# A change to a kernel

A Trainium2 kernel in raw Bass. Each change is traced through the code before it is run; then its result is given, and at the end why.

## The inputs

From the reference program:

~~~python
kernel_name = 'mk_adaln_d1_jaxref_r4_8b40f5'
~~~

The reference program's inputs, by name, type and shape:

~~~text
L0_attn_x: float32 [4, 1024, 256]
L0_attn_Wq: float32 [256, 256]
L0_attn_bq: float32 [256]
L0_attn_Wk: float32 [256, 256]
L0_attn_bk: float32 [256]
L0_attn_Wv: float32 [256, 256]
L0_attn_bv: float32 [256]
L0_ffn_gate_w: float32 [256, 8]
L0_ffn_dense_1_w: float32 [8, 1024, 256]
L0_ffn_dense_1_b: float32 [8, 1024]
L0_ffn_dense_2_w: float32 [8, 256, 512]
L0_ffn_dense_2_b: float32 [8, 256]
L0_c: float32 [4, 256]
L0_wmod: float32 [256, 1536]
~~~

## The kernel

This version passes the check below. Parts that the changes do not touch are left out, as marked.

~~~python
import math
from contextlib import ExitStack
import numpy as np
import concourse.bass as bass
from concourse import mybir
ALU = mybir.AluOpType
ACT = mybir.ActivationFunctionType
F32 = mybir.dt.float32
BF16 = mybir.dt.bfloat16
FP16 = mybir.dt.float16
I32 = mybir.dt.int32
U32 = mybir.dt.uint32
AX_X = mybir.AxisListType.X
P = 128
BATCH, SEQ, D = 4, 1024, 256
TOKENS = BATCH * SEQ
KD = D // P
# ... lines 18 to 20 left out
BLK = 512
NBLK = TOKENS // BLK
TPB = BLK // P
TILES = TOKENS // P
PAIRS = TOKENS * TOP_K
PCOLS = PAIRS // P
SUB = 2
# ... lines 28 to 31 left out
OUT_ROWS = TOKENS + SUB * P
EPS_UNIT, EPS_LN = 1e-8, 1e-5
ALPHA, LIMIT = 1.702, 9.0
KEY, VAL, QRY = 0, 1, 2
SX, SW, SH = 8.0, 64.0, 16.0
SUP = SX * SW
# ... lines 38 to 41 left out
HI, LO = 0, 1
SPLIT = ((HI, HI), (LO, HI), (HI, LO))
WCH = 1024
RE, IM = 0, 1
def psum_plan():
    items = []
    for t in range(-1, NBLK + 2):
        if t + 1 < NBLK:
            items += [("z", t + 1, i) for i in range(6)] + [("ny", t + 1, 0)]
        if 0 <= t < NBLK:
# ... lines 52 to 57 stand in the diff
def adaln_moe_kernel(nc, x, wqkv, bqkv, gate_w, w1, b1, w2, b2, c_t, wmod, dft, idft, ident, tri, iota, out):
    place, order = psum_plan()
    ROT = 4
    h_scratch = nc.dram_tensor("h_scratch", (TOKENS, ROW), I32).ap()
    mod_tab = nc.dram_tensor("mod_tab", (BATCH, 4, D), I32).ap()
    x_blk = x.rearrange("(t j p) d -> t p j d", p=P, j=TPB)
    out_blk = out[0:TOKENS, :].rearrange("(t j p) d -> t p j d", p=P, j=TPB)
    hs_blk = h_scratch[:, 0:D].rearrange("(t j p) d -> t p j d", p=P, j=TPB)
    hs_gb = h_scratch[:, D:2 * D].rearrange("(b j p) d -> b p j d", p=P, b=BATCH)
    hs_pw = h_scratch[:, 2 * D:ROW].rearrange("(t p) d -> p t d", p=P)
    with ExitStack() as ctx:
        def sb(name, shape, dt=F32):
            return ctx.enter_context(nc.sbuf_tensor(name, shape, dt))
        def sem(name):
            return ctx.enter_context(nc.semaphore(name))
        def sems(name, n):
            return [sem(f"{name}{i}") for i in range(n)]
        w1_sb = sb("w1_sb", [P, 2, EXPERTS * KD * 2 * HID], FP16)
# ... lines 76 to 83 stand in the diff
            cursor[0] += n
            assert cursor[0] <= REGION, cursor
            return region[:, cursor[0] - n:cursor[0]]
        XS = 4
        x_sb = carve(XS * TPB * D).rearrange("p (s j d) -> p s j d", s=XS, j=TPB)
        n_sb = carve(TPB * D).rearrange("p (j d) -> p j d", j=TPB)
        h_t = carve(KD * BLK).rearrange("p (k n) -> p k n", k=KD)
        z_flat = carve(2 * 6 * BLK)
        z = z_flat.rearrange("p (s c r n) -> p s c r n", s=2, c=3, r=2)
        sq = carve(6 * BLK).rearrange("p (c r n) -> p c r n", c=3, r=2)
        m_flat = carve(2 * 3 * BLK)
        mag = m_flat.rearrange("p (s c n) -> p s c n", s=2, c=3)
        den = carve(BLK)
        rec = carve(BLK)
        uk = carve(2 * BLK).rearrange("p (r n) -> p r n", r=2)
        p_flat = carve(4 * BLK)
        prod = p_flat.rearrange("p (a r n) -> p a r n", a=2, r=2)
        s_flat = carve(4 * BLK)
        s_run = s_flat.rearrange("p (s r n) -> p s r n", s=2, r=2)
        x2 = carve(TPB * D).rearrange("p (j d) -> p j d", j=TPB)
        h2_parts = carve(TPB * D).bitcast(FP16).rearrange("p (j a d) -> p j a d", j=TPB, a=2)
        h2_rows = h2_parts.rearrange("p j a d -> p (j a d)").bitcast(I32).rearrange("p (j d) -> p j d", j=TPB)
        mod_bc = carve(BATCH * 3 * D).rearrange("p (b m d) -> p b m d", b=BATCH, m=3)
# ... lines 107 to 110 left out
        gate_h = carve(KD * EXPERTS).bitcast(FP16).rearrange("p (a k e) -> p a k e", a=2, k=KD)
        tri_sb = carve(2 * P).rearrange("p (a n) -> p a n", a=2)
        bias_f = carve(9)
        sca_t = carve(4 * BATCH).rearrange("p (w k b) -> p w k b", w=2, k=KD)
# ... lines 115 to 181 left out
        ps = ctx.enter_context(nc.psum_tensor("ps", [P, 8, 512], F32))
        TP, OUT, ROT0 = 0, 2, 4
        def rot(item):
            return ps[:, ROT0 + place[item] % ROT, :]
        c_in, sca_in, wmod_in, wraw_in, bq_in, ident_in, const_in, bias_in, mod_out, mod_in = (sem(n) for n in (
            "c_in sca_in wmod_in wraw_in bq_in ident_in const_in bias_in mod_out mod_in").split())
        x_in = sems("x_in", XS)
        x2_out, h2_out = sem("x2_out"), sem("h2_out")
        (sig_done, silu_done, sca_mm, sca_copied, sca_ready, pe_setup, act_setup, mod_mm, mod_copied, mod_ready, ga_ready,
         ln1_stats, ln1_agg, ln1_var, ln1_std, ln1_rstd, n_ready, tp_done, ht_ready, z_mm, z_ready, sq_ready,
         mag_ready, root_ready, eps_ready, den_ready, all_ready, rec_ready, rkv_ready, rq_ready, uk_ready,
         prod_ready, scan_ready, uq_ready, x1_ready, g_ready, nymm, ny_read, ny_absd, ny_rec, ny_unitd, ny_kvd,
         pre_mm, tot_read, ny_sum, ny_done, row_mm, row_ready, idft_done, x2_ready, ln2_stats,
         ln2_agg, ln2_var, ln2_std, ln2_rstd, h2_mid, h2_ready, tp2_done, h2t_ready, gate_mm, gate_ready) = (
            sem(n) for n in (
                "sig_done silu_done sca_mm sca_copied sca_ready pe_setup act_setup mod_mm mod_copied mod_ready ga_ready "
                "ln1_stats ln1_agg ln1_var ln1_std ln1_rstd n_ready tp_done ht_ready z_mm z_ready sq_ready "
                "mag_ready root_ready eps_ready den_ready all_ready rec_ready rkv_ready rq_ready uk_ready "
                "prod_ready scan_ready uq_ready x1_ready g_ready nymm ny_read ny_absd ny_rec ny_unitd ny_kvd "
                "pre_mm tot_read ny_sum ny_done row_mm row_ready idft_done x2_ready ln2_stats "
                "ln2_agg ln2_var ln2_std ln2_rstd h2_mid h2_ready tp2_done h2t_ready gate_mm gate_ready").split())
# ... lines 203 to 212 stand in the diff
            "pw_set pw_ready gb_out pw_out spare_out").split())
        (up_g, up_v, gs_ready, gs_clip, v_ready, h_ready, hid_ready, down_done,
         y_ready, b1_ready) = (sem(n) for n in (
            "up_g up_v gs_ready gs_clip v_ready h_ready hid_ready down_done "
            "y_ready b1_ready").split())
        block = ctx.enter_context(nc.Block())
        def bank_free(e, item):
            n = place[item] - ROT
# ... lines 221 to 240 stand in the diff
            return [w2_sb[:, a, (n - W1_CHUNKS) * WCH:(n - W1_CHUNKS + 1) * WCH] for a in (HI, LO)]
        @block.sync
        def _(sp):
            sp.dma_start(wraw, wqkv).then_inc(wraw_in, 16)
            sp.dma_start(wmod_sb[:, :, 0:2 * D], wmod[:, :, 0:2 * D]).then_inc(sca_in, 16)
            sp.dma_start(x_sb[:, 0], x_blk[0]).then_inc(x_in[0], 16)
# ... lines 247 to 265 stand in the diff
                    load_weights(sp, n)
                sp.wait_ge(h2_lo, t + 1)
                sp.dma_start(hs_blk[t], h2_rows).then_inc(h2_out, 16)
            sp.wait_ge(gate_ready, NBLK)
            sp.wait_ge(x2_out, 16 * NBLK)
            sp.wait_ge(h2_out, 16 * NBLK)
            sp.wait_ge(tp2_done, KD * NBLK)
            sp.wait_ge(idft_done, NBLK)
            sp.dma_start(iota_all, iota).then_inc(iota_in, 16)
            for e in range(EXPERTS):
                if 2 * NBLK + 2 + e < W_CHUNKS:
                    load_weights(sp, 2 * NBLK + 2 + e)
            sp.dma_start(b1_t.rearrange("p e a q -> p (e a q)"), b1).then_inc(bias_in, 16)
            sp.dma_start(b2_bc, b2.partition_broadcast(P)).then_inc(bias_in, 16)
            sp.wait_ge(pw_ready, 1)
            sp.dma_start(hs_pw, pw_row.rearrange("p t a -> p (t a)").bitcast(I32).rearrange("p (t a) -> p t a", a=4)
                         ).then_inc(pw_out, 16)
            sp.wait_ge(gb_out, 16 * BATCH)
            sp.wait_ge(spare_out, 16)
            sp.wait_ge(pw_out, 16)
            for t in range(MOE_TILES):
                sp.wait_ge(gathered[t % XG], 16 * SUB * (t // XG + 1))
                if t >= 2:
                    sp.wait_ge(up_v, 2 * (t - 1))
                for u in range(SUB):
                    sp.dma_start_transpose(xg_t[:, t % 2, :, u * P:(u + 1) * P], xg[:, t % XG, u, 0:2 * D]
                                           ).then_inc(xgt[t % 2], 16)
            for i in range(2):
                sp.wait_ge(scattered[i], 16 * SUB * ((MOE_TILES + 1 - i) // 2))
        @block.tensor
        def _(pe):
            def transform_weights():
                pe.wait_ge(wraw_in, 32)
                for c in range(3):
                    for kd in range(KD):
                        for ke in range(KD):
# ... lines 302 to 307 stand in the diff
                        lhs = dft_sb[:, ke, r * P:(r + 1) * P] if r < 2 else alt_rep
                        mm = pe.matmul(ps[:, 6, 3 * r:3 * r + 3], lhs, bq_sb[:, ke, :],
                                       start=(ke == 0), stop=(ke == KD - 1))
                mm.then_inc(pe_setup, 1)
            def scale_columns():
                pe.wait_ge(sca_in, 16)
                pe.wait_ge(silu_done, 1)
                for w in range(2):
                    for kd in range(KD):
                        for ke in range(KD):
                            at = w * D + kd * P
                            mm = pe.matmul(ps[:, 7, (w * KD + kd) * BATCH:(w * KD + kd + 1) * BATCH],
                                           wmod_sb[:, ke, at:at + P], c_silu[:, ke, :],
                                           start=(ke == 0), stop=(ke == KD - 1))
                mm.then_inc(sca_mm, 1)
            def modulation_rows():
                pe.wait_ge(wmod_in, 16)
                for half in range(2):
                    for ke in range(KD):
                        mm = pe.matmul(ps[0:BATCH, OUT + half, :], c_silu[:, ke, :],
# ... lines 328 to 330 left out
            def transpose_rows(src, t, done):
                for k in range(KD):
                    for j in range(TPB):
                        mm = pe.transpose(ps[:, TP + k, j * P:(j + 1) * P], src[:, j, k * P:(k + 1) * P],
                                          ident_sb[:])
                    mm.then_inc(done, 1)
            def project(t):
                pe.wait_ge(n_ready, TPB * (t + 1))
                if t == 0:
                    pe.wait_ge(ident_in, 16)
                    pe.wait_ge(act_setup, 7)
                    pe.wait_ge(sca_copied, 1)
                if t >= 1:
                    pe.wait_ge(ht_ready, KD * t)
                if t >= 4:
                    pe.wait_ge(h2t_ready, KD * (t - 3))
                transpose_rows(n_sb, t, tp_done)
                pe.wait_ge(ht_ready, KD * (t + 1))
                for i in range(6):
                    c, r = i // 2, i % 2
                    bank_free(pe, ("z", t, i))
                    for k in range(KD):
                        mm = pe.matmul(rot(("z", t, i)), w_spec[:, c, k, r * P:(r + 1) * P], h_t[:, k, :],
                                       start=(k == 0), stop=(k == KD - 1))
                    mm.then_inc(z_mm, 1)
                bank_free(pe, ("ny", t, 0))
                for j in range(TPB):
                    for k in range(KD):
                        mm = pe.matmul(rot(("ny", t, 0))[:, 3 * j:3 * j + 3], h_t[:, k, j * P:(j + 1) * P],
                                       w_spec[:, :, k, 2 * P], start=(k == 0), stop=(k == KD - 1))
                mm.then_inc(nymm, 1)
            def nyquist_sums(t):
# ... lines 363 to 365 left out
                bank_free(pe, ("pre", t, 0))
                pe.matmul(rot(("pre", t, 0))[:, 0:TPB], tri_sb[:, 0, :], ny_kv, start=True, stop=True)
                pe.matmul(rot(("pre", t, 0))[:, TPB:2 * TPB], tri_sb[:, 1, :], ny_kv, start=True,
                          stop=True).then_inc(pre_mm, 1)
            def gate_rows(t):
                pe.wait_ge(h2_lo, t + 1)
                pe.wait_ge(ht_ready, KD * min(t + 4, NBLK))
                for k in range(KD):
                    bank = ps[:, TP + k, :].bitcast(FP16)
                    for a in (HI, LO):
                        for j in range(TPB):
                            mm = pe.transpose(bank[:, a * BLK + j * P:a * BLK + (j + 1) * P],
                                              h2_parts[:, j, a, k * P:(k + 1) * P], ident_h[:])
                    mm.then_inc(tp2_done, 1)
            def gate(t):
                pe.wait_ge(h2t_ready, KD * (t + 1))
                bank_free(pe, ("gate", t, 0))
                for j in range(TPB):
                    n = 0
                    for k in range(KD):
                        cols = h_t[:, k, :].bitcast(FP16)
                        for xa, wa in SPLIT:
                            mm = pe.matmul(rot(("gate", t, 0))[:, j * EXPERTS:(j + 1) * EXPERTS],
                                           cols[:, xa * BLK + j * P:xa * BLK + (j + 1) * P], gate_h[:, wa, k, :],
# ... lines 390 to 395 stand in the diff
                for j in range(TPB):
                    mm = pe.transpose(rot(("row", t, 0))[0:1, j * P:(j + 1) * P], ny_g[:, j:j + 1], ident_sb[:])
                mm.then_inc(row_mm, 1)
            def inverse(t):
                pe.wait_ge(row_ready, t + 1)
# ... lines 401 to 406 left out
                for j in range(TPB):
                    for r in range(2):
                        mm = pe.matmul(ps[:, OUT + j // 2, (j % 2) * D:(j % 2 + 1) * D],
# ... lines 410 to 416 stand in the diff
                    project(t + 1)
                if t == -1:
                    modulation_rows()
                if t >= 2:
                    gate_rows(t - 2)
                if 0 <= t < NBLK:
# ... lines 423 to 428 stand in the diff
            pe.wait_ge(cast_done, 1)
            pe.matmul(ps[:, 0, :], tri_b[:, 0, :], onehot_b, start=True, stop=True)
            pe.matmul(ps[:, 1, :], tri_b[:, 1, :], onehot_b, start=True, stop=True).then_inc(rank_mm, 1)
            for c in range(PCOLS):
                g = c // GRP % 2
                pe.wait_ge(hi_made, c + 1)
                pe.matmul(ps[:, 2, 0:SLOT_COLS], lo_hot[:, g, c % GRP, :], hi_hot[:, g, c % GRP, :],
                          start=(c == 0), stop=(c == PCOLS - 1)).then_inc(perm_mm, 1)
            YB, GV = 2, 4
            def up(t, s, e, rows):
                pe.wait_ge(xgt[s], 16 * SUB * rows)
                for half in range(2):
                    for a, freed, done in ((0, gs_ready, up_g), (1, v_ready, up_v)):
                        if not isinstance(t, int) or t >= 1:
                            pe.wait_ge(freed, 2 * t + half - 1)
                        for f in (2 * half, 2 * half + 1):
                            n = 0
                            for k in range(KD):
                                for wa in (HI, LO):
                                    w = w1_sb[:, wa, bass.ds(e * (KD * 2 * HID) + (k * 2 + a) * HID + f * P, P)]
                                    for xa in (HI, LO)[:2 - wa]:
                                        mm = pe.matmul(ps[:, GV + 2 * half + a, (f % 2) * MT:(f % 2 + 1) * MT], w,
# ... lines 451 to 454 left out
            def down(t, s, e):
# ... lines 456 to 458 left out
                for u in range(SUB):
                    n = 0
                    for k in range(KF):
                        for wa in (HI, LO):
                            w = w2_sb[:, wa, bass.ds(e * (KF * D) + k * D, D)]
                            for xa in (HI, LO)[:2 - wa]:
                                mm = pe.matmul(ps[:, YB + s, u * D:(u + 1) * D], hid[:, s, xa, k, u * P:(u + 1) * P], w,
# ... lines 466 to 471 left out
            def six_turns(n):
                e = experts(n)
                for m in range(XG):
                    t = XG * n + m
                    up(t + 1, (m + 1) % 2, e[m + 1], 3 * n + (m + 1) // 2 + 1)
# ... lines 477 to 483 stand in the diff
            six_turns(0)
            with pe.Fori(1, SIX) as n:
                six_turns(n)
# ... lines 487 to 494 left out
        def _(act):
            nc.scalar.dma_start(c_sb, c_t).then_inc(c_in, 16)
            nc.scalar.dma_start(dft_sb, dft[:, :, 0:NF]).then_inc(wraw_in, 16)
            nc.scalar.dma_start(ident_sb[:], ident).then_inc(ident_in, 16)
            nc.scalar.dma_start(alt_rep, tri[:, 3, :]).then_inc(bq_in, 16)
            nc.scalar.dma_start(bq_sb, bqkv).then_inc(bq_in, 16)
            nc.scalar.dma_start(idft_sb, idft).then_inc(const_in, 16)
            nc.scalar.dma_start(gate_sb, gate_w).then_inc(const_in, 16)
            nc.scalar.dma_start(tri_sb, tri[:, 0:2, :]).then_inc(const_in, 16)
# ... lines 504 to 517 stand in the diff
                for half in range(2):
                    act.wait_ge(mod_mm, half + 1)
                    nc.scalar.activation(mod_rows[:, 2 * half:2 * half + 2, :],
                                         ps[0:BATCH, OUT + half, :].rearrange("b (m d) -> b m d", m=2),
                                         ACT.Copy).then_inc(mod_copied, 1)
# ... lines 523 to 525 left out
            def spectra(t):
# ... lines 527 to 529 left out
                for k in range(KD):
# ... lines 531 to 535 left out
                    nc.scalar.activation(h_t[:, k, :], ps[:, TP + k, :], ACT.Identity,
                                         bias=sca_t[:, 0, k, b:b + 1],
                                         scale=sca_t[:, 1, k, b:b + 1]).then_inc(ht_ready, 1)
            def evacuate(t):
# ... lines 540 to 544 left out
                for i in range(6):
                    c, r = i // 2, i % 2
                    act.wait_ge(z_mm, 6 * t + i + 1)
                    nc.scalar.activation(z[:, t % 2, c, r, :], rot(("z", t, i)), ACT.Identity,
# ... lines 549 to 558 left out
            def roots(t):
                act.wait_ge(mag_ready, t + 1)
                nc.scalar.activation(mag[:, t % 2], mag[:, t % 2], ACT.Sqrt).then_inc(root_ready, 1)
            def gate_rows(t):
                for k in range(KD):
# ... lines 564 to 566 left out
                    nc.scalar.activation(h_t[:, k, :].bitcast(FP16), ps[:, TP + k, :].bitcast(FP16),
                                         ACT.Copy).then_inc(h2t_ready, 1)
            def gate(t):
                act.wait_ge(gate_mm, t + 1)
                nc.scalar.activation(gates[:, t * TPB:(t + 1) * TPB, :],
                                     rot(("gate", t, 0))[:, 0:TPB * EXPERTS].rearrange("p (j e) -> p j e", j=TPB),
                                     ACT.Copy, scale=1.0 / (SX * SW)).then_inc(gate_ready, 1)
            def split_rows(t):
                act.wait_ge(h2_ready, TPB * (t + 1))
                if t == 0:
                    act.wait_ge(mod_out, 16)
                if t >= 1:
                    act.wait_ge(h2_out, 16 * t)
                    act.wait_ge(tp2_done, KD * t)
# ... lines 581 to 592 stand in the diff
                nc.scalar.activation(prod[0:1, 0, IM, :], rot(("row", t, 0))[0:1, :], ACT.Copy).then_inc(row_ready, 1)
            weights_in()
            project(1)
            for t in range(-1, NBLK + 2):
# ... lines 597 to 600 left out
                    gate_rows(t - 2)
                if t + 1 < NBLK:
                    squares(t + 1)
                if t == -1:
# ... lines 605 to 626 stand in the diff
            def gate_half(t, e):
                for half in range(2):
                    act.wait_ge(up_g, 2 * t + half + 1)
                    if half == 0 and (not isinstance(t, int) or t >= 1):
                        act.wait_ge(h_ready, t)
                    for f in range(2):
                        ins = nc.scalar.activation(gs[:, 2 * half + f, :], ps[:, 4 + 2 * half, f * MT:(f + 1) * MT],
                                                   ACT.Gelu_apprx_sigmoid, scale=1.0 / SUP,
                                                   bias=b1_t[:, bass.ds(e, 1), 0, 2 * half + f])
                    ins.then_inc(gs_ready, 1)
            def high(t, s):
# ... lines 638 to 640 left out
                nc.scalar.activation(hid[:, s, HI], vv[:, s], ACT.Copy, scale=SH / SUP).then_inc(hid_hi, 1)
# ... lines 642 to 665 left out
        def _(dve):
            V = nc.vector
            dve.wait_ge(sig_done, 1)
            V.tensor_tensor(c_silu, c_sb, c_sig, ALU.mult).then_inc(silu_done, 1)
            dve.wait_ge(silu_done, 1)
            def gate_parts():
# ... lines 672 to 681 stand in the diff
                V.tensor_scalar(sca_t[:, 1], sca_t[:, 1], 1.0, None, ALU.add).then_inc(sca_ready, 1)
            def modulation():
                dve.wait_ge(mod_copied, 2)
                g = mod_rows[:, 0::3, :]
                V.tensor_scalar(mod_tmp, g, 0.0, 2.0, ALU.is_ge, ALU.mult).then_inc(mod_ready, 1)
                dve.wait_ge(mod_ready, 1)
                V.scalar_tensor_tensor(out=g, in0=g, scalar=-1.0, in1=g, op0=ALU.mult,
                                       op1=ALU.max).then_inc(mod_ready, 1)
                V.tensor_scalar(mod_rows[:, 2, :], mod_rows[:, 2, :], 1.0, SX, ALU.add, ALU.mult).then_inc(mod_ready, 1)
                V.tensor_scalar(mod_rows[:, 1, :], mod_rows[:, 1, :], SX, None, ALU.mult).then_inc(mod_ready, 1)
# ... lines 692 to 694 left out
                V.scalar_tensor_tensor(out=g, in0=mod_tmp, scalar=-1.0, in1=g, op0=ALU.add,
                                       op1=ALU.mult).then_inc(mod_ready, 1)
            def moments(src, w, t, s_stats, s_agg, s_var, mvt, sd):
# ... lines 698 to 703 left out
                V.tensor_scalar(sd, mvt[:, :, 1], EPS_LN, None, ALU.add).then_inc(s_var, 1)
# ... lines 705 to 707 left out
            def ln1_rows(t):
                dve.wait_ge(ln1_std, t + 1)
                V.reciprocal(rstd[:, t % 2, :], rstd[:, t % 2, :]).then_inc(ln1_rstd, 1)
                dve.wait_ge(ln1_rstd, t + 1)
                if t >= 1:
                    dve.wait_ge(tp_done, KD * t)
                for j in range(TPB):
                    V.tensor_scalar(n_sb[:, j, :], x_sb[:, t % XS, j, :], mv1[:, t % 2, j, 0:1],
                                    rstd[:, t % 2, j:j + 1], ALU.subtract, ALU.mult).then_inc(n_ready, 1)
            def nyquist_units(t):
                dve.wait_ge(nymm, t + 1)
                V.tensor_tensor(ny, rot(("ny", t, 0))[:, 0:3 * TPB].rearrange("p (j c) -> p j c", j=TPB),
                                bias_f[:, 6:9].unsqueeze(1).to_broadcast([P, TPB, 3]), ALU.add).then_inc(ny_read, 1)
                dve.wait_ge(ny_read, t + 1)
                V.scalar_tensor_tensor(out=ny_abs, in0=ny, scalar=-1.0, in1=ny, op0=ALU.mult,
                                       op1=ALU.max).then_inc(ny_absd, 1)
                dve.wait_ge(ny_absd, 2 * t + 1)
                V.tensor_scalar(ny_abs, ny_abs, EPS_UNIT, None, ALU.add).then_inc(ny_absd, 1)
# ... lines 726 to 728 left out
                V.tensor_tensor(ny_unit, ny, ny_abs, ALU.mult).then_inc(ny_unitd, 1)
                dve.wait_ge(ny_unitd, t + 1)
                V.tensor_tensor(ny_kv, ny_unit[:, :, KEY], ny_unit[:, :, VAL], ALU.mult).then_inc(ny_kvd, 1)
            def nyquist_apply(t):
# ... lines 733 to 737 left out
                V.tensor_copy(ny_pre, rot(("pre", t, 0))[:, 0:TPB]).then_inc(ny_sum, 1)
                dve.wait_ge(tot_read, 2 * t + 1)
                s = t % 2
                V.tensor_tensor_scan(ny_tot[:, s, 1:TPB + 1], rot(("pre", t, 0))[:, TPB:2 * TPB],
                                     ny_unit[:, :, QRY], ny_tot[:, s, 0:1], ALU.add, ALU.bypass).then_inc(tot_read, 1)
                dve.wait_ge(tot_read, 2 * t + 2)
                dve.wait_ge(ny_sum, 2 * t + 1)
                V.tensor_tensor(ny_pre, ny_pre, ny_tot[:, s, 0:TPB], ALU.add).then_inc(ny_sum, 1)
                dve.wait_ge(ny_sum, 2 * t + 2)
                V.tensor_tensor(ny_g, ny_pre, ny_unit[:, :, QRY], ALU.mult).then_inc(ny_done, 1)
# ... lines 748 to 762 stand in the diff
                V.tensor_tensor(z[:, s, QRY], z[:, s, QRY], mag[:, s, QRY, :].unsqueeze(1).to_broadcast([P, 2, BLK]),
                                ALU.mult).then_inc(uq_ready, 1)
                V.tensor_tensor(uk, z[:, s, KEY], mag[:, s, KEY, :].unsqueeze(1).to_broadcast([P, 2, BLK]),
                                ALU.mult).then_inc(uk_ready, 1)
# ... lines 767 to 769 left out
                for a in range(2):
                    V.tensor_tensor(prod[:, a], z[:, s, VAL], uk[:, a, :].unsqueeze(1).to_broadcast([P, 2, BLK]),
                                    ALU.mult).then_inc(prod_ready, 1)
# ... lines 773 to 776 left out
                V.tensor_tensor_scan(s_run[:, s, RE, :], prod[:, 0, RE, :], prod[:, 1, IM, :],
                                     0.0 if first else s_run[:, 1 - s, RE, BLK - 1:BLK],
                                     ALU.add, ALU.subtract).then_inc(scan_ready, 1)
                V.tensor_tensor_scan(s_run[:, s, IM, :], prod[:, 0, IM, :], prod[:, 1, RE, :],
                                     0.0 if first else s_run[:, 1 - s, IM, BLK - 1:BLK],
                                     ALU.add, ALU.add).then_inc(scan_ready, 1)
            def unbind(t):
                dve.wait_ge(x1_ready, 2 * (t + 1))
                V.tensor_tensor(prod[:, 0, RE, :], prod[:, 0, RE, :], prod[:, 1, IM, :], ALU.add).then_inc(g_ready, 1)
                V.tensor_tensor(prod[:, 0, IM, :], prod[:, 1, RE, :], prod[:, 0, IM, :], ALU.subtract).then_inc(g_ready, 1)
            def magnitudes(t):
                dve.wait_ge(sq_ready, 3 * (t + 1))
                V.tensor_tensor(mag[:, t % 2], sq[:, :, RE, :], sq[:, :, IM, :], ALU.add).then_inc(mag_ready, 1)
# ... lines 790 to 800 stand in the diff
                    dve.wait_ge(h2_lo, t)
                V.tensor_tensor(x2, ps[:, OUT:OUT + 2, :].rearrange("p a (j d) -> p (a j) d", d=D),
                                x_sb[:, t % XS], ALU.add).then_inc(x2_ready, 1)
                dve.wait_ge(x2_ready, t + 1)
                moments(x2, 1, t, ln2_stats, ln2_agg, ln2_var, mv[:, 1], rstd[:, 2, :])
            def ln2_rows(t):
# ... lines 807 to 810 left out
                for j in range(TPB):
                    V.scalar_tensor_tensor(out=x2[:, j, :], in0=x2[:, j, :], scalar=mv[:, 1, j, 0:1],
                                           in1=mod_bc[:, b, 2, :], op0=ALU.subtract, op1=ALU.mult).then_inc(h2_mid, 1)
                dve.wait_ge(ln2_rstd, t + 1)
                for j in range(TPB):
                    dve.wait_ge(h2_mid, TPB * t + j + 1)
# ... lines 817 to 824 stand in the diff
                if 0 <= t < NBLK:
                    nyquist_units(t)
                    bind(t)
# ... lines 828 to 836 left out
                if t == -1:
                    ln1_rows(1)
                    modulation()
                    magnitudes(0)
                if t >= 0 and t + 2 < NBLK:
                    ln1_rows(t + 2)
                if t >= 1:
# ... lines 844 to 852 stand in the diff
                steps[0] += 1
                ins.then_inc(route, 1)
                dve.wait_ge(route, steps[0])
            dve.wait_ge(gate_ready, NBLK)
# ... lines 857 to 859 left out
            dve.wait_ge(iota_in, 16)
# ... lines 861 to 864 left out
            V.tensor_tensor(pw_tmp[:, 0, :], best[:, :, 1], best[:, :, 0], ALU.subtract).then_inc(w_sub, 1)
# ... lines 866 to 870 left out
            step(V.tensor_tensor(onehot, pick[:].unsqueeze(2).to_broadcast([P, PCOLS, EXPERTS]),
                                 iota_sb[:, 0:EXPERTS].unsqueeze(1).to_broadcast([P, PCOLS, EXPERTS]), ALU.is_equal))
# ... lines 873 to 877 left out
            step(V.tensor_scalar(pw_tmp[:, 0, :], pw_tmp[:, 1, :], 1.0, None, ALU.add))
            step(V.reciprocal(pw_row[:, :, 0], pw_tmp[:, 0, :]))
            step(V.tensor_tensor(pw_tmp[:, 1, :], pw_row[:, :, 0], pw_tmp[:, 1, :], ALU.mult))
            V.tensor_tensor(pw_row[:, :, 1], pw_tmp[:, 1, :], pw_row[:, :, 0], ALU.subtract).then_inc(pw_ready, 1)
# ... lines 882 to 910 left out
            for c in range(PCOLS):
# ... lines 912 to 917 left out
                V.tensor_scalar(hi_hot[:, g, c % GRP, :], iota_sb[:, 0:SLOT_COLS], slot_hl[:, 1, c:c + 1],
                                pair_no[:, c:c + 1], ALU.is_equal, ALU.mult).then_inc(hi_made, 1)
# ... lines 920 to 928 left out
            V.scalar_tensor_tensor(out=te_word, in0=sixes[:, 1:SIX + 2, 0], scalar=float(8 ** XG), in1=words,
                                   op0=ALU.mult, op1=ALU.add).then_inc(tiles_ready, 1)
# ... lines 931 to 938 left out
            V.tensor_scalar(gather_idx, perm[:, 1, :], -1.0, 0.0, ALU.add, ALU.max).then_inc(tiles_ready, 1)
# ... lines 940 to 943 left out
            V.scalar_tensor_tensor(out=scatter_idx, in0=perm[:, 1, :], scalar=-1.0, in1=perm[:, 2, :],
                                   op0=ALU.add, op1=ALU.add).then_inc(tiles_ready, 1)
            dve.wait_ge(tiles_ready, 3)
            dve.wait_ge(bias_in, 16 * 2)
            V.tensor_scalar(b1_t[:, :, 1, :], b1_t[:, :, 1, :], 1.0, SUP, ALU.add, ALU.mult).then_inc(b1_ready, 1)
# ... lines 949 to 951 left out
            def hidden(t, s, e):
# ... lines 953 to 963 left out
                V.scalar_tensor_tensor(out=vv[:, s], in0=vv[:, s], scalar=(1.0 - LIMIT) * SUP, in1=gs,
                                       op0=ALU.max, op1=ALU.mult).then_inc(h_ready, 1)
            def low(t, s):
                dve.wait_ge(hid_hi, t + 1)
                V.scalar_tensor_tensor(out=hid[:, s, LO], in0=vv[:, s], scalar=SH / SUP, in1=hid[:, s, HI],
                                       op0=ALU.mult, op1=ALU.subtract).then_inc(hid_ready, 1)
            def rows_out(t, s, q, e, free):
                for u in range(SUB):
                    V.tensor_scalar(pw_now[:, s, u:u + 1], weights[:, q, u, 1:2], second[:, bass.ds(SUB * t + u, 1)],
                                    weights[:, q, u, 0:1], ALU.mult, ALU.add).then_inc(pw_set, 1)
# ... lines 974 to 976 left out
                for u in range(SUB):
                    V.scalar_tensor_tensor(out=y_sb[:, s, u, :], in0=ps[:, 2 + s, u * D:(u + 1) * D],
                                           scalar=1.0 / (SH * SW), in1=b2_bc[:, bass.ds(e * D, D)],
                                           op0=ALU.mult, op1=ALU.add).then_inc(y_mid, 1)
                for u in range(SUB):
                    dve.wait_ge(pw_set, SUB * t + u + 1)
                    dve.wait_ge(y_mid, SUB * t + u + 1)
                    V.scalar_tensor_tensor(out=y_sb[:, s, u, :], in0=y_sb[:, s, u, :], scalar=pw_now[:, s, u:u + 1],
                                           in1=gains[:, q, u, :], op0=ALU.mult, op1=ALU.mult).then_inc(y_ready, 1)
# ... lines 986 to 1006 left out
                turn(t + m, m, m, e[m + 1], e[m], 16 * SUB * ((t + m) // 2))
            rows_out(t + 2, 0, 2, e[2], 16 * SUB * ((t + 2) // 2))
        @block.gpsimd
# ... lines 1010 to 1023 stand in the diff
                    for r in range(2):
                        ins = G.tensor_tensor(prod[:, a, r, :], s_run[:, s, a, :], z[:, s, QRY, r, :], ALU.mult)
                    ins.then_inc(x1_ready, 1)
                if s == 0:
                    if b == 0:
                        pool.wait_ge(const_in, 48)
                        pool.wait_ge(mod_in, 16)
                    if b >= 2:
                        pool.wait_ge(idft_done, 2 * (b - 1))
# ... lines 1033 to 1039 stand in the diff
                at = SUB * t + u
                if t >= XG:
                    pool.wait_ge(xgt[t % 2], 16 * SUB * ((t - XG) // 2 + 1))
                    pool.wait_ge(y_ready, at - XG * SUB + 1)
                G.indirect_dma_start(out=xg_rows[:, t % XG, u, :], out_offset=None, in_=h_scratch,
                                     in_offset=bass.IndirectOffsetOnAxis(ap=gather_idx[:, at:at + 1], axis=0)
                                     ).then_inc(gathered[t % XG], 16)
            def scatter(t, u):
                at = SUB * t + u
                pool.wait_ge(y_ready, at + 1)
                if u == 0 and t >= 1:
                    pool.wait_ge(scattered[1 - t % 2], 16 * SUB * ((t + 1) // 2))
                G.indirect_dma_start(out=out,
                                     out_offset=bass.IndirectOffsetOnAxis(ap=scatter_idx[:, at:at + 1], axis=0),
                                     in_=y_sb[:, t % 2, u, :], in_offset=None, compute_op=ALU.add
# ... lines 1055 to 1057 left out
            pool.wait_ge(gb_out, 16 * BATCH)
            pool.wait_ge(spare_out, 16)
# ... lines 1060 to 1119 left out
~~~

## The check

Each version is built for the chip and then run in the instruction-level simulator with its race detector on. The run must end, and the outputs must be finite and agree with the reference within bounds. A version can fail by a data race, a semaphore race, a deadlock, NaN or inf, wrong values, a read of memory that it has not written, or a refusal by the build. The simulator fills memory that was never written with NaN and refuses most reads of bytes that still belong to an earlier tile. The race detector takes semaphore waits and drains, with what follows from them, as order. Queue order serves between TensorE's matmuls and transposes, except in the row-tile case below; on another engine it does not order a compute instruction's write after an earlier compute instruction's read, whatever the distance. It also counts as data races, when nothing orders them, two engines on one PSUM bank and 32-partition quadrant, reads included; two matmuls from different row tiles of one tiling mode into one bank and quadrant; and two Pool instructions in which different Q7 cores both read or both write the same 16 partitions, the cores being counted from each operand's start partition. A wait on an engine's compute instruction covers its earlier compute instructions. Most reads of SBUF or PSUM bytes last written under another tensor's name are refused, padding included.

## Change 1, to the kernel above

~~~diff
--- before.py
+++ after.py
@@ -52,6 +52,8 @@
             items.append(("pre", t, 0))
         if t >= 2:
             items.append(("gate", t - 2, 0))
+        if 1 <= t <= NBLK:
+            items += [("lo", t - 1, i) for i in range(4)]
         if 0 <= t < NBLK:
             items.append(("row", t, 0))
     return {item: n for n, item in enumerate(items)}, items
@@ -76,8 +78,11 @@
         w_stage = sb("w_stage", [P, 2, WCH])
         ident_sb = sb("ident_sb", [P, P])
         ident_h = sb("ident_h", [P, P], FP16)
+        ident_sw = sb("ident_sw", [P, P])
+        ident_neg = sb("ident_neg", [P, P], FP16)
+        gb_bc = sb("gb_bc", [P, 2, D])
         gates = sb("gates", [P, TILES, EXPERTS])
-        REGION = 33296
+        REGION = 33616
         region = sb("region", [P, REGION])
         cursor = [0]
         def carve(n):
@@ -203,10 +208,10 @@
         (route, cast_done, rank_mm, w_exp, hi_made, perm_mm, tiles_ready, w_sub) = (
             sem(n) for n in "route cast_done rank_mm w_exp hi_made perm_mm tiles_ready w_sub".split())
         w_in = sems("w_in", 2)
-        iota_in = sem("iota_in")
+        iota_in, gb_in = sem("iota_in"), sem("gb_in")
         w_lo = sems("w_lo", 2)
-        w_scaled, w_hi, gate_split, h2_hi, h2_lo, hid_hi, y_mid = (sem(n) for n in (
-            "w_scaled w_hi gate_split h2_hi h2_lo hid_hi y_mid").split())
+        lo_mm, w_scaled, w_hi, gate_split, h2_hi, h2_lo, hid_hi, y_mid = (sem(n) for n in (
+            "lo_mm w_scaled w_hi gate_split h2_hi h2_lo hid_hi y_mid").split())
         gathered = sems("gathered", XG)
         xgt, scattered = sems("xgt", 2), sems("scattered", 2)
         pw_set, pw_ready, gb_out, pw_out, spare_out = (sem(n) for n in (
@@ -221,20 +226,18 @@
             if n >= 0:
                 kind, t, i = order[n]
                 s, v = {"z": (z_ready, 6 * t + i + 1), "ny": (ny_read, t + 1), "pre": (ny_sum, 2 * t + 2),
-                        "gate": (gate_ready, t + 1), "row": (row_ready, t + 1)}[kind]
+                        "gate": (gate_ready, t + 1), "lo": (w_lo[i // 2 % 2], 2 * t + i % 2 + 1), "row": (row_ready, t + 1)}[kind]
                 e.wait_ge(s, v)
         W1_CHUNKS = EXPERTS * KD * 2 * HID // WCH
         W_CHUNKS = W1_CHUNKS + EXPERTS * KF * D // WCH
         def load_weights(sp, n):
             if n >= 2:
-                sp.wait_ge(w_lo[n % 2], n // 2)
+                sp.wait_ge(w_lo[n % 2], low_count(n - 2))
             src = w1[:, n * WCH:(n + 1) * WCH] if n < W1_CHUNKS else w2[:, (n - W1_CHUNKS) * WCH:
                                                                          (n - W1_CHUNKS + 1) * WCH]
             sp.dma_start(w_stage[:, n % 2, :], src).then_inc(w_in[n % 2], 16)
-        def scaled_first(n):
-            return n % 2 == 0 or n >= 2 * NBLK
-        def high_count(n):
-            return n + 1 if n >= 2 * NBLK else n + 2 if n % 2 == 0 else n
+        def low_count(n):
+            return 2 * (n // 2 + 1) if n < 2 * NBLK else NBLK + n // 2 + 1
         def parts_of(n):
             if n < W1_CHUNKS:
                 return [w1_sb[:, a, n * WCH:(n + 1) * WCH] for a in (HI, LO)]
@@ -247,19 +250,26 @@
             sp.dma_start(wmod_sb[:, :, 2 * D:6 * D], wmod[:, :, 2 * D:6 * D]).then_inc(wmod_in, 16)
             for t in range(1, XS):
                 sp.dma_start(x_sb[:, t], x_blk[t]).then_inc(x_in[t], 16)
-            sp.dma_start(out[TOKENS:OUT_ROWS, :], x[0:OUT_ROWS - TOKENS, :]).then_inc(spare_out, 16)
             for n in range(2):
                 load_weights(sp, n)
             sp.wait_ge(mod_ready, 6)
             sp.dma_start(mod_tab, mod_rows.bitcast(I32)).then_inc(mod_out, 16)
             sp.wait_ge(mod_out, 16)
             sp.dma_start(mod_bc.bitcast(I32), mod_tab[:, 0:3, :].partition_broadcast(P)).then_inc(mod_in, 16)
+            sp.dma_start(gb_bc[:].bitcast(I32), mod_tab[0:2, 3, :].partition_broadcast(P)).then_inc(gb_in, 16)
             for t in range(NBLK):
                 sp.wait_ge(x2_ready, t + 1)
                 sp.dma_start(out_blk[t], x2).then_inc(x2_out, 16)
-                if t < BATCH:
-                    gain = mod_tab[t, 3, :].partition_broadcast(P).unsqueeze(1).to_broadcast([P, SEQ // P, D])
-                    sp.dma_start(hs_gb[t], gain).then_inc(gb_out, 16)
+                if t == 2:
+                    sp.wait_ge(gb_out, 16 * 2)
+                    sp.dma_start(gb_bc[:].bitcast(I32), mod_tab[2:4, 3, :].partition_broadcast(P)).then_inc(gb_in, 16)
+                b = t if t < 2 else t - 1
+                if t != 2 and b < BATCH:
+                    sp.wait_ge(gb_in, 16 * (b // 2 + 1))
+                    gain = gb_bc[:, b % 2, :].bitcast(I32).unsqueeze(1).to_broadcast([P, SEQ // P, D])
+                    sp.dma_start(hs_gb[b], gain).then_inc(gb_out, 16)
+                if t == BATCH + 1:
+                    sp.dma_start(out[TOKENS:OUT_ROWS, :].rearrange("(u p) d -> p u d", p=P), gb_bc[:, 0:SUB, :]).then_inc(spare_out, 16)
                 if t + XS < NBLK:
                     sp.dma_start(x_sb[:, (t + XS) % XS], x_blk[t + XS]).then_inc(x_in[t % XS], 16)
                 for n in (2 * t + 2, 2 * t + 3):
@@ -302,6 +312,7 @@
                             mm = pe.matmul(ps[:, c * KD + kd, 0:NF], wraw[:, c, ke, kd * P:(kd + 1) * P],
                                            dft_sb[:, ke, :], start=(ke == 0), stop=(ke == KD - 1))
                         mm.then_inc(pe_setup, 1)
+                scale_columns()
                 pe.wait_ge(bq_in, 32)
                 for r in range(3):
                     for ke in range(KD):
@@ -390,6 +401,15 @@
                                            start=(n == 0), stop=(n == 3 * KD - 1))
                             n += 1
                 mm.then_inc(gate_mm, 1)
+            def low_weights(t):
+                pe.wait_ge(gate_split, 4)
+                for i in range(4):
+                    n, at = 2 * t + i // 2, (i % 2) * BLK
+                    pe.wait_ge(w_hi, n + 1)
+                    bank_free(pe, ("lo", t, i))
+                    pe.matmul(rot(("lo", t, i)), ident_sw[:], w_stage[:, n % 2, at:at + BLK], start=True, stop=False)
+                    pe.matmul(rot(("lo", t, i)), ident_neg[:], parts_of(n)[HI][:, at:at + BLK],
+                              start=False, stop=True).then_inc(lo_mm, 1)
             def nyquist_row(t):
                 pe.wait_ge(ny_done, t + 1)
                 bank_free(pe, ("row", t, 0))
@@ -410,7 +430,6 @@
                                        prod[:, 0, r, j * P:(j + 1) * P], idft_ga[:, (t // 2) % 2, r, :],
                                        start=(r == 0), stop=(r == 1))
                 mm.then_inc(idft_done, 1)
-            scale_columns()
             transform_weights()
             for t in range(-1, NBLK + 2):
                 if t + 1 < NBLK:
@@ -423,6 +442,8 @@
                     nyquist_sums(t)
                 if t >= 2:
                     gate(t - 2)
+                if 1 <= t <= NBLK:
+                    low_weights(t - 1)
                 if 0 <= t < NBLK:
                     nyquist_row(t)
                     inverse(t)
@@ -477,7 +498,7 @@
                     down(t, m % 2, e[m])
             pe.wait_ge(w_hi, W_CHUNKS)
             for i in range(2):
-                pe.wait_ge(w_lo[i], W_CHUNKS // 2)
+                pe.wait_ge(w_lo[i], low_count(W_CHUNKS - 2 + i))
             pe.wait_ge(tiles_ready, 3)
             e = experts(0)
             up(0, 0, e[0], 1)
@@ -504,14 +525,14 @@
             act.wait_ge(c_in, 16)
             nc.scalar.activation(c_sig, c_sb, ACT.Sigmoid).then_inc(sig_done, 1)
             def weights_in():
-                act.wait_ge(sca_mm, 1)
-                nc.scalar.activation(sca_t.rearrange("p w k b -> p (w k b)"), ps[:, 7, 0:4 * BATCH],
-                                     ACT.Copy).then_inc(sca_copied, 1)
                 for n in range(6):
                     act.wait_ge(pe_setup, n + 1)
                     nc.scalar.activation(w_spec[:, n // KD, n % KD, :], ps[:, n, 0:NF], ACT.Copy).then_inc(act_setup, 1)
                     if n == 3:
                         project(0)
+                act.wait_ge(sca_mm, 1)
+                nc.scalar.activation(sca_t.rearrange("p w k b -> p (w k b)"), ps[:, 7, 0:4 * BATCH],
+                                     ACT.Copy).then_inc(sca_copied, 1)
                 act.wait_ge(pe_setup, 7)
                 nc.scalar.activation(bias_f, ps[:, 6, 0:9], ACT.Copy).then_inc(act_setup, 1)
             def modulation_rows():
@@ -581,12 +602,18 @@
                 nc.scalar.activation(h2_parts[:, :, HI, :], x2, ACT.Copy).then_inc(h2_hi, 1)
             def split_weights(n):
                 act.wait_ge(w_in[n % 2], 16 * (n // 2 + 1))
-                if scaled_first(n):
-                    nc.scalar.activation(w_stage[:, n % 2, :], w_stage[:, n % 2, :], ACT.Copy,
-                                         scale=SW).then_inc(w_scaled, 1)
-                    act.wait_ge(w_scaled, n // 2 + 1 if n < 2 * NBLK else n - NBLK + 1)
-                nc.scalar.activation(parts_of(n)[HI], w_stage[:, n % 2, :], ACT.Copy,
-                                     scale=1.0 if scaled_first(n) else SW).then_inc(w_hi, 1)
+                nc.scalar.activation(parts_of(n)[HI], w_stage[:, n % 2, :], ACT.Copy, scale=SW).then_inc(w_hi, 1)
+            def split_scaled(n):
+                act.wait_ge(w_in[n % 2], 16 * (n // 2 + 1))
+                nc.scalar.activation(w_stage[:, n % 2, :], w_stage[:, n % 2, :], ACT.Copy,
+                                     scale=SW).then_inc(w_scaled, 1)
+                act.wait_ge(w_scaled, n - 2 * NBLK + 1)
+                nc.scalar.activation(parts_of(n)[HI], w_stage[:, n % 2, :], ACT.Copy).then_inc(w_hi, 1)
+            def low_weights(t):
+                for i in range(4):
+                    act.wait_ge(lo_mm, 4 * t + i + 1)
+                    nc.scalar.activation(parts_of(2 * t + i // 2)[LO][:, (i % 2) * BLK:(i % 2 + 1) * BLK],
+                                         rot(("lo", t, i)), ACT.Copy).then_inc(w_lo[i // 2], 1)
             def nyquist_row(t):
                 act.wait_ge(row_mm, t + 1)
                 act.wait_ge(g_ready, 2 * (t + 1))
@@ -605,22 +632,23 @@
                     modulation_rows()
                 if t >= 2:
                     gate(t - 2)
+                if 1 <= t <= NBLK:
+                    low_weights(t - 1)
                 if 0 <= t < NBLK:
                     nyquist_row(t)
                 if 1 <= t <= NBLK:
                     std2(t - 1)
                 if t >= 0 and t + 2 < NBLK:
                     project(t + 2)
-                if 0 <= t < NBLK:
-                    split_weights(2 * t + 1)
                 if t + 1 < NBLK:
                     roots(t + 1)
+                if 1 <= t <= NBLK:
+                    split_rows(t - 1)
                 if 0 <= t < NBLK:
                     split_weights(2 * t)
-                if 1 <= t <= NBLK:
-                    split_rows(t - 1)
+                    split_weights(2 * t + 1)
             for n in range(2 * NBLK, W_CHUNKS):
-                split_weights(n)
+                split_scaled(n)
                 if n == 2 * NBLK + 2:
                     act.wait_ge(w_sub, 1)
                     nc.scalar.activation(pw_tmp[:, 1, :], pw_tmp[:, 0, :], ACT.Exp).then_inc(w_exp, 1)
@@ -672,10 +700,12 @@
                 dve.wait_ge(ident_in, 16)
                 dve.wait_ge(const_in, 48)
                 V.tensor_copy(ident_h[:], ident_sb[:]).then_inc(gate_split, 1)
+                V.tensor_scalar(ident_sw[:], ident_sb[:], SW, None, ALU.mult).then_inc(gate_split, 1)
+                V.tensor_scalar(ident_neg[:], ident_sb[:], -1.0, None, ALU.mult).then_inc(gate_split, 1)
                 V.tensor_scalar(gate_sb, gate_sb, SW, None, ALU.mult).then_inc(gate_split, 1)
-                dve.wait_ge(gate_split, 2)
+                dve.wait_ge(gate_split, 4)
                 V.tensor_copy(gate_h[:, HI], gate_sb).then_inc(gate_split, 1)
-                dve.wait_ge(gate_split, 3)
+                dve.wait_ge(gate_split, 5)
                 V.tensor_tensor(gate_h[:, LO], gate_sb, gate_h[:, HI], ALU.subtract).then_inc(gate_split, 1)
             def scale_columns():
                 dve.wait_ge(sca_copied, 1)
@@ -748,15 +778,18 @@
             def bind(t):
                 s = t % 2
                 dve.wait_ge(root_ready, t + 1)
-                V.tensor_scalar(mag[:, s], mag[:, s], EPS_UNIT, None, ALU.add).then_inc(eps_ready, 1)
+                V.tensor_scalar(mag[:, s, VAL, :], mag[:, s, VAL, :], EPS_UNIT, None, ALU.add).then_inc(eps_ready, 1)
                 dve.wait_ge(eps_ready, t + 1)
-                V.tensor_tensor(den, mag[:, s, KEY, :], mag[:, s, VAL, :], ALU.mult).then_inc(den_ready, 1)
+                V.scalar_tensor_tensor(out=den, in0=mag[:, s, KEY, :], scalar=EPS_UNIT, in1=mag[:, s, VAL, :],
+                                       op0=ALU.add, op1=ALU.mult).then_inc(den_ready, 1)
                 dve.wait_ge(den_ready, t + 1)
-                V.tensor_tensor(rec, den, mag[:, s, QRY, :], ALU.mult).then_inc(all_ready, 1)
+                V.scalar_tensor_tensor(out=rec, in0=mag[:, s, QRY, :], scalar=EPS_UNIT, in1=den,
+                                       op0=ALU.add, op1=ALU.mult).then_inc(all_ready, 1)
                 dve.wait_ge(all_ready, t + 1)
                 V.reciprocal(rec, rec).then_inc(rec_ready, 1)
                 dve.wait_ge(rec_ready, t + 1)
-                V.tensor_tensor(mag[:, s, KEY, :], rec, mag[:, s, QRY, :], ALU.mult).then_inc(rkv_ready, 1)
+                V.scalar_tensor_tensor(out=mag[:, s, KEY, :], in0=mag[:, s, QRY, :], scalar=EPS_UNIT, in1=rec,
+                                       op0=ALU.add, op1=ALU.mult).then_inc(rkv_ready, 1)
                 dve.wait_ge(rkv_ready, t + 1)
                 V.tensor_tensor(mag[:, s, QRY, :], rec, den, ALU.mult).then_inc(rq_ready, 1)
                 dve.wait_ge(rq_ready, t + 1)
@@ -790,11 +823,6 @@
             def low_rows(t):
                 dve.wait_ge(h2_hi, t + 1)
                 V.tensor_tensor(h2_parts[:, :, LO, :], x2, h2_parts[:, :, HI, :], ALU.subtract).then_inc(h2_lo, 1)
-            def low_weights(n):
-                dve.wait_ge(w_hi, high_count(n))
-                hi, lo = parts_of(n)
-                V.scalar_tensor_tensor(out=lo, in0=w_stage[:, n % 2, :], scalar=SW, in1=hi,
-                                       op0=ALU.mult, op1=ALU.subtract).then_inc(w_lo[n % 2], 1)
             def residual(t):
                 dve.wait_ge(idft_done, t + 1)
                 if t >= 1:
@@ -817,8 +845,8 @@
                     V.scalar_tensor_tensor(out=x2[:, j, :], in0=x2[:, j, :], scalar=rstd[:, 2, j:j + 1],
                                            in1=mod_bc[:, b, 1, :], op0=ALU.mult, op1=ALU.add).then_inc(h2_ready, 1)
             ln1_moments(0)
+            ln1_rows(0)
             scale_columns()
-            ln1_rows(0)
             ln1_moments(1)
             gate_parts()
             for t in range(-1, NBLK + 1):
@@ -844,9 +872,7 @@
                     if t == 1:
                         dve.wait_ge(mod_in, 16)
                     ln2_rows(t - 1)
-                if 0 <= t < NBLK:
-                    low_weights(2 * t + 1)
-                if t >= 1:
+                if t >= NBLK - 1:
                     low_rows(t - 1)
             steps = [0]
             def step(ins):
@@ -1010,14 +1036,17 @@
         def _(pool):
             G = nc.gpsimd
             def low_weights(n):
-                pool.wait_ge(w_hi, high_count(n))
+                pool.wait_ge(w_hi, n + 1)
                 hi, lo = parts_of(n)
                 G.tensor_tensor(lo, w_stage[:, n % 2, :], hi, ALU.subtract).then_inc(w_lo[n % 2], 1)
+            def low_rows(t):
+                pool.wait_ge(h2_hi, t + 1)
+                G.tensor_tensor(h2_parts[:, :, LO, :], x2, h2_parts[:, :, HI, :], ALU.subtract).then_inc(h2_lo, 1)
             for t in range(NBLK):
                 s, b = t % 2, t // 2
-                if t >= 1:
+                if t >= 2:
                     pool.wait_ge(all_ready, t + 1)
-                    low_weights(2 * (t - 1))
+                    low_rows(t - 2)
                 pool.wait_ge(uq_ready, t + 1)
                 pool.wait_ge(scan_ready, 2 * (t + 1))
                 for a in range(2):
@@ -1033,7 +1062,6 @@
                     for r in range(2):
                         ins = G.tensor_tensor(idft_ga[:, b % 2, r, :], idft_sb[:, r, :], mod_bc[:, b, 0, :], ALU.mult)
                     ins.then_inc(ga_ready, 1)
-            low_weights(2 * NBLK - 2)
             for n in range(2 * NBLK, W_CHUNKS):
                 low_weights(n)
             def gather(t, u):
~~~

### Trace

1. Hunks in order.
 - `psum_plan` gains four `lo` items per t in 1..8.
 - New SBUF: `ident_sw`, `ident_neg`, `gb_bc`; REGION +320.
 - New semaphores `gb_in`, `lo_mm`.
 - `bank_free` gains `lo`; `low_count` replaces `scaled_first`/`high_count`.
 - SP: gain rows go through `gb_bc`; the spare rows of `out` are stored from `gb_bc` at t=5.
 - PE: `scale_columns` moves behind the six setup groups; new `low_weights`.
 - Act: `sca_t` copy later; `split_weights`, `split_scaled`, `low_weights`; `split_rows` precedes the splits.
 - DVE: two more identities, fused `bind`, `ln1_rows(0)` earlier, `low_weights` removed, `low_rows` only from t=7.
 - Pool: `low_rows(t-2)`; low weights only for n>=16.

2. PSUM plan against issue order. PE at t runs `project(t+1)`, `nyquist_sums(t)`, `gate(t-2)`, `low_weights(t-1)`, `nyquist_row(t)`: z, ny, pre, gate, lo, row, as planned. In a middle trip lo0 waits for z5, lo1 for ny, lo2 for pre, lo3 for gate, row for lo0, and the next z0 to z3 for lo1, lo2, lo3, row. At t=8 gate(6) waits for lo(6,1). Act evacuates lo before `nyquist_row` and before the next evacuation, so each freeing event precedes the need. Each lo tile is 512 fp32, one bank.

3. `w_lo` counts. Act increments `w_lo[i // 2]` for i=0..3, twice per chunk. `bank_free` asks `2*t+i%2+1`: for t=0, 1 and 2; for t=7, 15 and 16. Loading chunk 2 asks `low_count(0)`=2; chunk 16 asks `low_count(14)`=16; chunk 18 asks 8+8+1=17. PE finally asks `low_count(22)`=`low_count(23)`=20, that is 16+4. Two engines increment these semaphores, but Pool's first `low_weights(16)` waits `w_hi` 17, issued by Act after its own last low copies. No wait can be met by the wrong increment.

4. Do the low values come out right? `ident_sw` is 64·I in fp32 and gives 64w; `ident_neg` in fp16 with the HI part subtracts hi, with `start=False` on the same bank. Both factors are exactly representable. By the Trainium skill's PSUM page, a matmul without `first_mm` adds where the bit is set, and the preceding start matmul set those columns. No other group opens in that bank between them. PE waits `gate_split` 4, which covers all identities, and `w_hi` n+1. The reload of `w_stage` waits through `w_lo`, `lo_mm` and Act, which covers both readers.

5. Weight cycle. SP at t-1 loads chunk 2t after `w_lo[0]`>=2t, raised by Act `low_weights(t-1)` at Act trip t. Act then reaches `split_weights(2t)` at the end of trip t. PE's low matmuls at t need chunks 2t-2 and 2t-1, split at the end of Act trip t-1. No cycle here. The last trip: Act t=7 splits 14 and 15, both engines use them at t=8, and SP at t=7 then loads 16 and 17.

6. Can the move of `low_rows` to Pool deadlock? Pool at t waits `all_ready` t+1, from DVE `bind(t)`, then `h2_hi` t-1, from Act trip t-1. PE `gate_rows(t-2)` at t needs `h2_lo` t-1. `bind(t)` directly follows `nyquist_units(t)` at the head of the DVE trip and needs `root_ready` t+1 from Act trip t-1. `residual(t)` waits `h2_lo` t; would it precede `bind(t+1)`? In the old program `low_rows(t-1)` ended DVE trip t, so on its single queue `residual(t)` has to lie in trip t+1, and the head of that trip is `bind(t+1)`. It is therefore behind the Pool trigger. SP's `h2_lo` t-1 at its trip t-2 is also met during DVE trip t, before `ln2_rows(t-1)` needs the x2 store.

7. `h2_lo` coverage: Pool does blocks 0..5 (t=2..7), DVE blocks 6 and 7 (t=7, 8), eight in all. DVE block 6 waits `h2_hi` 7; Act `split_rows(6)` waits `h2_out` 96; SP's store 5 waits `h2_lo` 6. The handover is ordered. Pool's write of LO follows `split_rows`, which waited for both readers (`h2_out`, `tp2_done`). Overwriting `x2` waits `h2_lo` in `residual`. Operands are SBUF only, so no PSUM operand bars Pool, and Pool's `low_weights` already runs the same fp32 and fp16 subtraction. `ident_h` and `gate_h` stay ordered before PE through `all_ready`.

8. Gain rows. t=0 and 1: `gb_in` 16, stores of b=0 and 1. t=2: `gb_out` 32, both stores landed, then reload. t=3 and 4: `gb_in` 32, b=2 and 3. t=5: the spare store reads finished bytes of `gb_bc`, [P,2,256] against 256 rows. `spare_out` is still awaited by Pool and SP. The total of `gb_out` is 64. The contents of the spare rows change to finite gains; those rows take padding scatters.

9. Setup. PE `scale_columns` writes bank 7 while Act reads banks 0..5; bias is bank 6. `project(0)` still waits `sca_copied` and `act_setup` 7. DVE `ln1_rows(0)` needs `ln1_std`, which Act gives at n==3 without any DVE scale column, so the swap removes a wait instead of closing a loop. DVE's silu precedes all of it. Aliases of `wmod_sb` stand in left-out lines; no printed line places them on `n_sb`.

10. `bind`: VAL gets eps in place; den=(K+eps)V'; rec=1/((Q+eps)den); KEY=(Q+eps)rec=1/den; QRY=rec·den=1/(Q+eps). Each in-place write waits the preceding reader's semaphore. The results equal the old ones.

11. Space in bytes per partition. `w1_sb` follows directly on line 75 and `w_stage` is line 76, so `w2_sb` is not between them and is taken as carved. Taking eight experts and HID 512: 65536 + 8192 + 512 + 256 + 512 + 256 + 2048 + 1024 + 134464 = 212800. The skill's SBUF page gives about 208 KiB usable, leaving next to nothing. Further `sb` calls in lines 115 to 181 cannot be excluded, so a build refusal stays possible but unproved.

12. Remaining: `split_scaled` waits `w_scaled` n-15, one per chunk from 16, correct since nothing else increments it now. Pool's `w_hi` n+1 matches Act's sequential order.

13. No fault follows from the printed lines. The riskiest new access is Pool's read of `x2` in `low_rows`, closed by `dve.wait_ge(h2_lo, t)` in `residual`. The forecast is a pass, with the narrow SBUF margin as the main doubt.

Verdict before the run: it passes the check (chance of passing: 80 in 100).

### Result

The version deadlocked.

~~~text
DeadlockException: Deadlock detected!
simulate(): machine quiescent with 14 timeline(s) still parked — deadlock:
  Core 0: PE waits for DVE, DVE waits for ACT, ACT waits for PE.
  The program has branches, so an instruction said to be still to come may never run.
  Core 0: PE is stuck at I-513 (Matmult, kernel.py:410): ny_read (Sem153) is 2 and must be >= 3. DVE I-7887 (TensorTensor, kernel.py:749) would add 1, but comes 17 instructions after I-7862, where DVE is stuck; 5 more instructions would add to it.
  Core 0: DVE is stuck at I-7862 (Reciprocal, kernel.py:740): ln1_std (Sem130) is 3 and must be >= 4. ACT I-6560 (Activation, kernel.py:546) would add 1, but comes 5 instructions after I-6551, where ACT is stuck; 4 more instructions would add to it.
  Core 0: ACT is stuck at I-6551 (Activation, kernel.py:615): lo_mm (Sem191) is 2 and must be >= 3. PE I-514 (Matmult, kernel.py:411) would add 1, but comes 1 instruction after I-513, where PE is stuck; 29 more instructions would add to it.
  Core 0: SP is stuck at I-74 (DMACopy, kernel.py:238): 
~~~

## Trying a fix

PE's line: I-513 needs `ny_read` 3, has 2. DVE's: I-7862, the reciprocal of `ln1_rows(3)`, needs `ln1_std` 4, has 3. ACT's: I-6551 needs `lo_mm` 3, has 2. SP's is cut. All three are in trip 1. Without a gate item there, `("lo", 0, 2)` reuses the bank of `("ny", 2, 0)`; from t=2 `("lo", t - 1, 1)` meets it. `nyquist_units(2)` opens DVE trip 2, behind `ln1_rows(3)`; its deviation comes from Act's `project(3)`, behind Act's `low_weights(0)`, which waits for PE. The added placement after `pre` and `gate` closes the ring. A repair needs lo banks freed without `ny_read` t+2. Moving Act's copies alone leaves PE waiting for next-trip DVE work; opening plan, PE and Act trips with lo needs at most `ny_read` t+1.

~~~diff
--- before.py
+++ after.py
@@ -47,4 +47,6 @@
     items = []
     for t in range(-1, NBLK + 2):
+        if 1 <= t <= NBLK:
+            items += [("lo", t - 1, i) for i in range(4)]
         if t + 1 < NBLK:
             items += [("z", t + 1, i) for i in range(6)] + [("ny", t + 1, 0)]
@@ -53,6 +55,4 @@
         if t >= 2:
             items.append(("gate", t - 2, 0))
-        if 1 <= t <= NBLK:
-            items += [("lo", t - 1, i) for i in range(4)]
         if 0 <= t < NBLK:
             items.append(("row", t, 0))
@@ -433,4 +433,6 @@
             transform_weights()
             for t in range(-1, NBLK + 2):
+                if 1 <= t <= NBLK:
+                    low_weights(t - 1)
                 if t + 1 < NBLK:
                     project(t + 1)
@@ -443,6 +445,4 @@
                 if t >= 2:
                     gate(t - 2)
-                if 1 <= t <= NBLK:
-                    low_weights(t - 1)
                 if 0 <= t < NBLK:
                     nyquist_row(t)
@@ -622,4 +622,6 @@
             project(1)
             for t in range(-1, NBLK + 2):
+                if 1 <= t <= NBLK:
+                    low_weights(t - 1)
                 if t + 1 < NBLK:
                     spectra(t + 1)
@@ -633,6 +635,4 @@
                 if t >= 2:
                     gate(t - 2)
-                if 1 <= t <= NBLK:
-                    low_weights(t - 1)
                 if 0 <= t < NBLK:
                     nyquist_row(t)
~~~

In a middle trip the four lo tiles now wait for `ny_read` t+1, `ny_sum` 2t, `gate_ready` t-2 and `row_ready` t, all met by the head of DVE trip t. Their `w_hi` 2t comes from the end of Act trip t-1, and z0 to z3 then wait for Act's lo copies at its head. Counts and space stay as they were. A hidden race or deadlock in later trips, through unprinted waits or Pool's `low_rows`, is the remaining risk. Chance of passing: 77 in 100.

The patched version passed the check.

The pass confirms that no ring is left with the lo items opening the plan, PE and Act trips; the patched version was not run on a chip. It cures the fault and keeps the whole change. It gives up that PE's transposes of `project(t + 1)` could be issued before the low products. "From t=2" holds through t=6: in trips 7 and 8 no ny tile is placed. The hunks were not tested singly. "A repair needs lo banks freed without `ny_read` t+2" is too strong: another order of the work on DVE or Act might break the ring too, and none was run.

## Why change 1 failed

`bank_free` makes a rotating item wait for the item `ROT` places earlier, on whichever engine last reads that bank. The wait is safe only if that read does not stand, in its own engine's queue, behind work that needs the waiting engines to move on. The rule comes from the code and the message.

Before the change, the bank of ny(t+1) was first wanted by an item of the next trip, so no such wait fell inside the same trip. A chip would hang too (not run); the Trainium skill's page on debugging hangs lists unsatisfiable semaphore waits as a cause.

The trace in hindsight. Step 2 went wrong: "Act evacuates lo before `nyquist_row` and before the next evacuation, so each freeing event precedes the need." It checked Act's order only, although the ny bank is freed by DVE's `ny_read`. It also ran a middle trip, where lo1 waits for ny, and never t=1, where lo2 does.

Following `ny_read` back was enough: the line where Act raises `ln1_std` is left out, but step 9 already takes it from Act. `nyquist_units(t)` reads block t, while PE at trip t asks for block t+1. `if t >= 0 and t + 2 < NBLK: ln1_rows(t + 2)` stands between, and in the diff Act's `low_weights(t - 1)` stands before `project(t + 2)`.

Step 5 said "No cycle here" after tracing only the weight chunks. Step 6 used DVE trip order but left out `ln1_rows` inside the trip. Step 13's "No fault follows from the printed lines" and its forecast of a pass rested on these gaps.

Step 11's doubt about space is settled: the version built and ran, and the patched version, with the same allocations, passed.

To carry over. When items are added to a rotating PSUM ring, recompute for the first and last trips, as well as for a middle one, which earlier item each one waits for. Then follow the engine that frees that bank back through its own queue, to see whether it needs something the waiting engines issue later.
